# A change to a kernel

A Trainium2 kernel in Tile. Each change is traced through the code before it is run; then its result is given, and at the end why.

## The inputs

From the reference program:

~~~python
kernel_name = 'mk_flamingo_gated_d1_seqx_r4_4e5f4d'
~~~

The reference program's inputs, by name, type and shape:

~~~text
x: float32 [8, 256, 512]
ctx_2048: float32 [8, 256, 512]
mask_BxS2_bk0: bool [8, 256]
g_xattn: float32 [1]
g_ffn: float32 [1]
L0_ffn_w_router: float32 [8, 512]
L0_ffn_w_gate: float32 [8, 192, 512]
L0_ffn_w_up: float32 [8, 192, 512]
L0_ffn_w_down: float32 [8, 512, 192]
~~~

## The kernel

This version passes the check below.

~~~python
import math
from contextlib import ExitStack
import concourse.bass as bass
import concourse.tile as tile
from concourse import mybir
from concourse.masks import make_identity
from concourse._compat import with_exitstack
FP = mybir.dt.float32
I32 = mybir.dt.int32
U32 = mybir.dt.uint32
AF = mybir.ActivationFunctionType
ALU = mybir.AluOpType
AX = mybir.AxisListType
PSUM = bass.MemoryType.PSUM
DRAM = bass.MemoryType.DRAM
PE, DVE, ACT, POOL, SP = (getattr(mybir.EngineType, n) for n in ("PE", "DVE", "Activation", "Pool", "SP"))
P = 128
B, S, D, M = 8, 256, 512, 256
E, I = 8, 192
T = B * S
TT = S // P
NT = T // P
HC = D // P
MC = M // P
IH = I // 2
LT = T // P
LS = 4
NS = LS * E
ND = 2 * (LT - LS)
NQ = NS + ND
EARLY = 4
CV = 64
NP = B // 2
N0 = 4
E1 = E + 1
LG, NM, DW, RS, R2 = D, D + E, D + E1, D + E1 + 1, D + E1 + 2
XU = D + E1 + 3
XW = D + 64
EPS = 1e-5
SC = 1.0 / math.sqrt(D)
BIG = 1e30
@with_exitstack
def gated_xattn_moe(ctx: ExitStack, tc: tile.TileContext, x, xT, ctxn, ctxT, mask, maskT, g_x, g_f, wr, wgu, wd, out):
    nc = tc.nc
    const = ctx.enter_context(tc.tile_pool(name="const", bufs=1))
    wp = ctx.enter_context(tc.tile_pool(name="w", bufs=1))
    xp = ctx.enter_context(tc.tile_pool(name="x", bufs=1))
    cp = ctx.enter_context(tc.tile_pool(name="ctx", bufs=3))
    wk = ctx.enter_context(tc.tile_pool(name="work", bufs=1))
    sm_ = ctx.enter_context(tc.tile_pool(name="small", bufs=4))
    rt = ctx.enter_context(tc.tile_pool(name="route", bufs=1))
    ps = ctx.enter_context(tc.tile_pool(name="ps", bufs=8, space=PSUM))
    dr = ctx.enter_context(tc.tile_pool(name="dr", bufs=1, space=DRAM))
    apart = []
    def make(pool, size, tag, bufs, shape, name):
        if not apart:
            return pool.tile(shape, FP, tag=tag, bufs=bufs, name=name)
        key = "bank" if tag == "ps" else name.split("_")[0]
        if key not in apart[0]:
            apart[0][key] = pool.tile([P, size], FP, tag=tag, bufs=bufs, name=name)
        n = math.prod(shape[1:])
        v = apart[0][key][0:shape[0], 0:n]
        return v if len(shape) == 2 else v.rearrange("p (a b) -> p a b", a=shape[1])
    def row(shape, name):
        return make(wk, 512, "row", 12, shape, name)
    def half(shape, name):
        return make(wk, 256, "half", 8, shape, name)
    def chunks(shape, name):
        return make(wk, 512, "xT", 4, shape, name)
    def bank(shape, name):
        return make(ps, 512, "ps", 8, shape, name)
    ident = const.tile([P, P], FP, name="ident")
    make_identity(nc, ident)
    ones = const.tile([P, P], FP, name="ones")
    nc.gpsimd.memset(ones, 1.0)
    expo = const.tile([P, 1], FP, name="expo")
    nc.gpsimd.memset(expo, -0.5)
    warm = const.tile([P, 1], FP, name="warm")
    nc.scalar.activation(warm, expo, AF.Exp)
    slot = const.tile([P, CV], FP, name="slot")
    nc.gpsimd.iota(slot, pattern=[[1, CV]], base=0, channel_multiplier=0, allow_small_or_imprecise_dtypes=True)
    mval = const.tile([P, MC, P], FP, name="mval")
    nc.gpsimd.memset(mval, 0.0)
    nc.gpsimd.iota(mval[:, :, 0], pattern=[[P, MC]], base=0, channel_multiplier=1, allow_small_or_imprecise_dtypes=True)
    mk0 = const.tile([P, B, MC], FP, name="mk0")
    nc.gpsimd.memset(mk0, 0.0)
    goff = const.tile([P, NP], FP, name="goff")
    for h in range(2):
        nc.gpsimd.iota(goff[h * CV:(h + 1) * CV, :], pattern=[[2 * M, NP]], base=h * M, channel_multiplier=0,
                       allow_small_or_imprecise_dtypes=True)
    below = const.tile([P, P], FP, name="below")
    nc.gpsimd.affine_select(out=below, in_=ones, pattern=[[1, P]], compare_op=ALU.is_gt, fill=0.0,
                            base=0, channel_multiplier=-1)
    busy = const.tile([P, D], FP, name="busy")
    nc.gpsimd.memset(busy, 0.0)
    mk8 = const.tile([P, B, MC], maskT.dtype, name="mk8")
    nc.sync.dma_start(out=mk8, in_=maskT)
    xall = xp.tile([P, NT, D], FP, name="xall")
    xs = [xall[:, i, :] for i in range(NT)]
    xTs = []
    def load_x(lo, hi):
        nc.sync.dma_start(out=xall[:, lo:hi, :], in_=x[lo * P:hi * P, :].rearrange("(i p) d -> p i d", p=P))
    def load_batch(b):
        t = cp.tile([P, HC, S], FP, tag="xT", bufs=3, name=f"xT_{b}")
        nc.sync.dma_start(out=t, in_=xT[b])
        xTs.append(t)
    wr_sb = wp.tile([P, HC, E], FP, name="wr_sb")
    nc.sync.dma_start(out=wr_sb, in_=wr)
    gates = const.tile([P, 2], FP, name="gates")
    nc.sync.dma_start(out=gates[:, 0:1], in_=g_x.unsqueeze(0).broadcast_to([P, 1]))
    nc.sync.dma_start(out=gates[:, 1:2], in_=g_f.unsqueeze(0).broadcast_to([P, 1]))
    load_x(0, TT)
    load_batch(0)
    load_batch(1)
    tg = const.tile([P, 2], FP, name="tg")
    wrc = wp.tile([P, HC, P], FP, name="wrc")
    GU, DN = HC * 2 * I, 2 * D
    wgu_sb = wp.tile([P, E * GU], FP, name="wgu_sb")
    wd_sb = wp.tile([IH, E * DN], FP, name="wd_sb")
    def load_half(n):
        e, part = divmod(n, 2)
        if part == 0:
            nc.sync.dma_start(out=wgu_sb[:, e * GU:(e + 1) * GU], in_=wgu[:, e * GU:(e + 1) * GU])
        else:
            nc.sync.dma_start(out=wd_sb[:, e * DN:(e + 1) * DN], in_=wd[:, e * DN:(e + 1) * DN])
    xc_d = dr.tile([T + 1, XW], FP, name="xc_d")
    mx = rt.tile([P, NT, 8], FP, name="mx")
    ix = rt.tile([P, NT, 8], U32, name="ix")
    table = bank([P, P], "table")
    ecol = const.tile([P, 4, E], FP, name="ecol")
    lbase = const.tile([1, E], FP, name="lbase")
    ltile = const.tile([P, E], FP, name="ltile")
    lfull = const.tile([1, E], FP, name="lfull")
    bump = const.tile([1, E], FP, name="bump")
    pick = const.tile([P, NS], FP, name="pick")
    cols = const.tile([P, P], FP, name="cols")
    idt = const.tile([P, NT, 2], FP, name="idt")
    prow = const.tile([P, 1], FP, name="prow")
    spare = const.tile([P, NQ], FP, name="spare")
    rowe = const.tile([P, E], FP, name="rowe")
    qplace = const.tile([P, ND], FP, name="qplace")
    zero = const.tile([1, XW], FP, name="zero")
    xadd = const.tile([P, NT, E1], FP, name="xadd")
    prs = [[const.tile([P, 2, CV], FP, name=f"pr_{h}_{t}") for t in range(TT)] for h in range(2)]
    xrs = [wk.tile([P, TT, XW], FP, name=f"xr_{k}") for k in range(4)]
    marks = [rt.tile([P, P], FP, name=f"mark_{k}") for k in range(2)]
    sofar = [rt.tile([P, P], FP, name=f"sofar_{k}") for k in range(2)]
    cTs = [cp.tile([P, HC, P + E1], FP, name=f"cT_{k}", bufs=1) for k in range(2)]
    KEEP = {}
    spacer = const.tile([1, 1], FP, name="spacer")
    def stats(src, nm):
        st = sm_.tile([P, 6], FP, tag="st", name=f"st_{nm}")
        nc.vector.bn_stats(st, src)
        mv = sm_.tile([P, 2], FP, tag="mv", name=f"mv_{nm}")
        nc.vector.bn_aggr(mv, st)
        return mv
    def turned(src, nm):
        pt = bank([P, HC, P], f"pt_{nm}")
        for c in range(HC):
            nc.tensor.transpose(pt[:, c, :], src[:, c * P:(c + 1) * P], ident)
        dst = chunks([P, HC, P], f"xT_{nm}")
        nc.scalar.copy(dst, pt)
        return dst
    cnt = rt.tile([P, B], FP, name="cnt")
    vgt = rt.tile([P, B], FP, name="vgt")
    hide = rt.tile([P, B, CV], FP, name="hide")
    vcol = rt.tile([P, NP], FP, name="vcol")
    nvcol = rt.tile([P, NP], FP, name="nvcol")
    many = rt.tile([1, 1], I32, name="many")
    few = rt.tile([P, 1], FP, name="few")
    gid = rt.tile([P, NP], U32, name="gid")
    mpos = rt.tile([P, B, MC], FP, name="mpos")
    cns = [cp.tile([P, D], FP, name=f"cn_{p}", tag="cn", bufs=NP) for p in range(NP)]
    cws = {}
    pidx = bank([P, P + NP], "pidx")
    def m_find():
        mkf = rt.tile([P, B, MC], FP, name="mkf")
        nc.vector.tensor_copy(mkf, mk8)
        nc.vector.tensor_copy(mk0[:, :, 1], mkf[:, :, 0])
        nc.vector.tensor_scalar(mpos, mkf, -1000.0, 1000.0, ALU.mult, ALU.add)
        pm, pn = bank([P, B, MC], "pm"), bank([P, B, MC], "pn")
        nc.tensor.matmul(pm, lhsT=below, rhs=mkf, start=True, stop=False)
        nc.tensor.matmul(pm, lhsT=ones, rhs=mk0, start=False, stop=True)
        nc.tensor.matmul(pn, lhsT=ones, rhs=mkf, start=True, stop=True)
        nc.vector.tensor_tensor(mpos, mpos, pm, ALU.add)
        KEEP["pn"] = pn
    def m_hot(p):
        oh = sm_.tile([P, MC, 2, CV], FP, tag="oh", bufs=2, name=f"oh_{p}")
        nc.vector.tensor_tensor(oh, slot.unsqueeze(1).unsqueeze(1).broadcast_to([P, MC, 2, CV]),
                                mpos.rearrange("p (n h) c -> p n c h", h=2)[:, p].unsqueeze(3).broadcast_to([P, MC, 2, CV]),
                                ALU.is_equal)
        KEEP["oh", p] = oh
    def m_pick(p):
        n, oh = P if p else 1, KEEP.pop(("oh", p))
        for c in range(MC):
            nc.tensor.matmul(pidx[:, p:p + n], lhsT=oh[:, c].rearrange("p h v -> p (h v)"), rhs=mval[:, c, 0:n],
                             start=(c == 0), stop=(c == MC - 1))
    def m_fetch(p):
        nc.vector.tensor_tensor(gid[:, p:p + 1], pidx[:, p:p + 1], goff[:, p:p + 1], ALU.add)
        nc.gpsimd.indirect_dma_start(out=cns[p], out_offset=None, in_=ctxn.rearrange("b m d -> (b m) d"),
                                     in_offset=bass.IndirectOffsetOnAxis(ap=gid[:, p:p + 1], axis=0))
    def m_count():
        nc.vector.tensor_reduce(cnt, KEEP.pop("pn"), AX.X, ALU.add)
        most = rt.tile([P, 1], FP, name="most")
        nc.vector.tensor_reduce(most, cnt, AX.X, ALU.max)
        nc.vector.tensor_copy(many, most[0:1, :])
        KEEP["most"] = most
    def m_gates():
        nc.vector.tensor_scalar(few, KEEP["most"], float(CV), None, ALU.is_le)
        nc.vector.tensor_scalar(vgt, cnt, 1.0, few, ALU.min, ALU.mult)
        nc.vector.tensor_scalar(vgt, vgt, tg[:, 0:1], None, ALU.mult)
        pairs = vgt.rearrange("p (n h) -> p h n", h=2)
        for h in range(2):
            nc.vector.tensor_copy(vcol[h * CV:(h + 1) * CV, :], pairs[h * CV:(h + 1) * CV, h, :])
        nc.vector.tensor_scalar(nvcol, vcol, -1.0, None, ALU.mult)
    def r_centre():
        pw = bank([P, HC, E], "pw")
        nc.tensor.matmul(pw, lhsT=ones, rhs=wr_sb, start=True, stop=True)
        wm = rt.tile([P, E], FP, name="wm")
        nc.vector.tensor_reduce(wm, pw.rearrange("p c e -> p e c"), AX.X, ALU.add)
        nc.vector.scalar_tensor_tensor(wrc[:, :, 0:E], wm.unsqueeze(1).broadcast_to([P, HC, E]), -1.0 / D, wr_sb,
                                       ALU.mult, ALU.add)
        for t in cTs:
            nc.gpsimd.tensor_copy(t[:, :, P:P + E1], wrc[:, :, 0:E1])
    def m_mean(p):
        if p:
            KEEP["cmv", p] = stats(cns[p], f"c{p}")
        else:
            whole, total = row([P, D], "whole"), sm_.tile([P, 1], FP, name="total")
            nc.scalar.activation(whole, cns[p], AF.Copy, scale=1.0 / D, accum_out=total)
            KEEP["cmv", p] = total
    def m_centre(p):
        g = row([P, D], f"cc_{p}")
        nc.scalar.activation(g, cns[p], AF.Identity, bias=KEEP["cmv", p][:, 0:1], scale=-1.0)
        KEEP["cc", p] = g
    def m_turn(p):
        g = KEEP.pop(("cc", p))
        pt = bank([P, HC, P], f"pt_c{p}")
        for c in range(HC):
            nc.tensor.transpose(pt[:, c, :], g[:, c * P:(c + 1) * P], ident)
        nc.scalar.copy(cTs[p % 2][:, :, 0:P], pt)
    def m_route(p):
        pc = bank([P, P], f"pc_{p}")
        for c in range(HC):
            nc.tensor.matmul(pc, lhsT=cTs[p % 2][:, c, 0:P], rhs=wrc[:, c, :], start=(c == 0), stop=(c == HC - 1))
        cws[p] = sm_.tile([P, P], FP, tag="cw", bufs=2, name=f"cw_{p}")
        nc.scalar.activation(cws[p], pc, AF.Copy, scale=nvcol[:, p:p + 1])
        nc.scalar.activation(cws[p][:, E:E1], KEEP.pop(("cmv", p))[:, 0:1], AF.Copy, scale=nvcol[:, p:p + 1])
        nc.scalar.activation(cns[p], cns[p], AF.Copy, scale=vcol[:, p:p + 1])
    def m_hide(b):
        nc.gpsimd.tensor_scalar(hide[:, b, :], slot, cnt[:, b:b + 1], BIG, ALU.is_ge, ALU.mult)
    def long_way():
        cT = wgu_sb[:, 0:HC * M].rearrange("p (c m) -> p c m", c=HC)
        cn = wgu_sb[:, HC * M:HC * M + MC * D].rearrange("p (c d) -> p c d", c=MC)
        mk = rt.tile([P, M], mask.dtype, name="mk")
        one = {k: rt.tile([P, n], FP, name=k) for k, n in
               (("l_st", 6), ("l_mv", 2), ("l_rs", 1), ("l_vg", 1), ("l_nmx", 1), ("l_den", 1), ("l_ng", 1))}
        mv, rs, vg, nmx, den, ng = (one[k] for k in ("l_mv", "l_rs", "l_vg", "l_nmx", "l_den", "l_ng"))
        load_x(TT, NT)
        for b in range(B):
            nc.gpsimd.dma_start(out=mk, in_=mask[b:b + 1, :].broadcast_to([P, M]))
            nc.gpsimd.dma_start(out=cT, in_=ctxT[b])
            nc.gpsimd.dma_start(out=cn, in_=ctxn[b].rearrange("(c p) d -> p c d", p=P))
            neg = half([P, M], "ln")
            nc.vector.tensor_scalar(neg, mk, -1.0, BIG, ALU.add, ALU.mult)
            nc.vector.tensor_reduce(vg, mk, AX.X, ALU.max)
            nc.vector.tensor_mul(vg, vg, tg[:, 0:1])
            for i in range(b * TT, (b + 1) * TT):
                nc.vector.bn_stats(one["l_st"], xs[i])
                nc.vector.bn_aggr(mv, one["l_st"])
                nc.gpsimd.tensor_scalar(mv[:, 1:2], mv[:, 1:2], EPS, None, ALU.add)
                nc.gpsimd.tensor_tensor(rs, mv[:, 1:2], expo, ALU.pow)
                nc.gpsimd.tensor_tensor(ng, mv[:, 0:1], rs, ALU.mult)
                nc.gpsimd.tensor_scalar(ng, ng, -1.0, None, ALU.mult)
                xa = row([P, D], "lx")
                nc.scalar.activation(xa, xs[i], AF.Identity, bias=ng, scale=rs)
                xaT = turned(xa, "l")
                psc = bank([P, M], "psc_l")
                for c in range(HC):
                    nc.tensor.matmul(psc, lhsT=xaT[:, c, :], rhs=cT[:, c, :], start=(c == 0), stop=(c == HC - 1))
                sc = half([P, M], "ls")
                nc.vector.tensor_tensor_reduce(sc, psc, neg, -SC, BIG, ALU.add, ALU.min, nmx)
                pr = half([P, M], "lp")
                nc.scalar.activation(pr, sc, AF.Exp, bias=nmx, scale=-1.0, accum_out=den)
                nc.vector.reciprocal(den, den)
                nc.gpsimd.tensor_tensor(den, den, vg, ALU.mult)
                ppt = bank([P, MC, P], "ppt_l")
                for c in range(MC):
                    nc.tensor.transpose(ppt[:, c, :], pr[:, c * P:(c + 1) * P], ident)
                prT = half([P, MC, P], "lt")
                nc.scalar.copy(prT, ppt)
                pav = bank([P, D], "pav_l")
                for c in range(MC):
                    nc.tensor.matmul(pav, lhsT=prT[:, c, :], rhs=cn[:, c, :], start=(c == 0), stop=(c == MC - 1))
                more = row([P, D], "lm")
                nc.scalar.activation(more, pav, AF.Copy, scale=den)
                nc.vector.tensor_add(xs[i], xs[i], more)
                moreT = turned(more, "l")
                plg = bank([P, E1], "plg_l")
                for c in range(HC):
                    nc.tensor.matmul(plg, lhsT=moreT[:, c, :], rhs=wrc[:, c, 0:E1], start=(c == 0), stop=(c == HC - 1))
                nc.scalar.copy(xadd[:, i, :], plg)
    def a_stats(i):
        if i % 2 == 0:
            KEEP["mv", i // 2] = sm_.tile([P, 2, 2], FP, tag="mvp", bufs=3, name=f"mvp_{i}")
        st = sm_.tile([P, 6], FP, tag="st", name=f"st_{i}")
        nc.vector.bn_stats(st, xs[i])
        nc.vector.bn_aggr(KEEP["mv", i // 2][:, i % 2, :], st)
    def a_scale(k):
        var = KEEP.pop(("mv", k))[:, :, 1]
        nc.gpsimd.tensor_scalar(var, var, float(D), D * EPS, ALU.mult, ALU.add)
        rs = sm_.tile([P, 2], FP, tag="rs", bufs=3, name=f"rs_{k}")
        nc.gpsimd.tensor_tensor(rs, var, expo.broadcast_to([P, 2]), ALU.pow)
        KEEP["rs", k] = rs
    def a_scores(i):
        b, t = divmod(i, TT)
        p, h = divmod(b, 2)
        both = bank([P, P + E1], f"psc_{i}")
        for c in range(HC):
            nc.tensor.matmul(both, lhsT=xTs[b][:, c, t * P:(t + 1) * P], rhs=cTs[p % 2][:, c, :],
                             start=(c == 0), stop=(c == HC - 1))
        sc = sm_.tile([P, CV], FP, tag="sc", bufs=2, name=f"sc_{i}")
        top = sm_.tile([P, 1], FP, tag="top", name=f"top_{i}")
        nc.vector.tensor_tensor_reduce(sc, both[:, h * CV:(h + 1) * CV], hide[:, b, :],
                                       KEEP["rs", i // 2][:, i % 2:i % 2 + 1], 10 * BIG, ALU.add, ALU.min, top)
        den = sm_.tile([P, 1], FP, tag="den", name=f"den_{i}")
        nc.scalar.activation(prs[h][t][:, h, :], sc, AF.Exp, bias=top, scale=-1.0, accum_out=den)
        xw = sm_.tile([P, E1], FP, tag="xw", name=f"xw_{i}")
        nc.vector.tensor_add(xw, both[:, P:P + E1], xadd[:, i, :])
        KEEP["den", i], KEEP["xw", i] = den, xw
    def a_probs(i):
        b, t = divmod(i, TT)
        r = sm_.tile([P, 1], FP, tag="r", name=f"r_{i}")
        nc.vector.reciprocal(r, KEEP.pop(("den", i)))
        ppt = bank([P, 2 * P], f"ppt_{i}")
        nc.tensor.transpose(ppt[:, 0:P], prs[b % 2][t].rearrange("p h v -> p (h v)"), ident)
        prT = half([P, P], f"prT_{i}")
        nc.scalar.copy(prT, ppt[:, 0:P])
        KEEP["prT", i], KEEP["r", i], KEEP["ppt", i] = prT, r, ppt
    def a_values(i):
        p, k, t = i // TT // 2, i // 2, i % 2
        if t == 0:
            KEEP["xr", k] = xrs[k % 4]
        lg = KEEP["xr", k][:, t, LG:LG + E1]
        prT, r, pcw = KEEP.pop(("prT", i)), KEEP.pop(("r", i)), KEEP.pop(("ppt", i))[:, P:2 * P]
        nc.tensor.matmul(pcw, lhsT=prT, rhs=cws[p], start=True, stop=True, skip_group_check=True)
        pav = bank([P, D], f"pav_{i}")
        nc.tensor.matmul(pav, lhsT=prT, rhs=cns[p], start=True, stop=True)
        nc.vector.scalar_tensor_tensor(lg, pcw[:, 0:E1], r, KEEP.pop(("xw", i)), ALU.mult, ALU.add)
        nc.vector.max(mx[:, i, :], lg[:, 0:E])
        nc.vector.max_index(ix[:, i, :], mx[:, i, :], lg[:, 0:E])
        if i == NT - 1:
            f_mark(k)
        nc.vector.scalar_tensor_tensor(xs[i], pav, r, xs[i], ALU.mult, ALU.add)
    def f_centre(i):
        xr = KEEP["xr", i // 2][:, i % 2, :]
        nc.scalar.activation(xr[:, 0:D], xs[i], AF.Identity, bias=xr[:, NM:NM + 1])
    def f_square(i):
        xr = KEEP["xr", i // 2][:, i % 2, :]
        if i % 2 == 0:
            KEEP["ve", i // 2] = sm_.tile([P, 2], FP, tag="ve", bufs=3, name=f"ve_{i}")
        square = row([P, D], f"sq_{i}")
        nc.scalar.activation(square, xr[:, 0:D], AF.Square, scale=2.0 / math.sqrt(D),
                             accum_out=KEEP["ve", i // 2][:, i % 2:i % 2 + 1])
    def f_scale(k):
        ve = KEEP.pop(("ve", k))
        d = sm_.tile([P, 2], FP, tag="d", bufs=3, name=f"d_{k}")
        by = nc.vector if k == NT // 2 - 1 else nc.gpsimd
        by.tensor_scalar(ve, ve, 4.0 * EPS, None, ALU.add)
        nc.gpsimd.tensor_tensor(KEEP["xr", k][:, :, RS], ve, expo.broadcast_to([P, 2]), ALU.pow)
        by.tensor_sub(d, mx[:, 2 * k:2 * k + 2, 1], mx[:, 2 * k:2 * k + 2, 0])
        KEEP["d", k] = d
    def f_weigh(k):
        xr, d = KEEP.pop(("xr", k)), KEEP.pop(("d", k))
        for t in range(2):
            nc.scalar.activation(d[:, t:t + 1], d[:, t:t + 1], AF.Tanh, scale=xr[:, t, RS:RS + 1])
        nc.scalar.activation(xr[:, :, R2], xr[:, :, RS], AF.Square)
        nc.scalar.activation(xr[:, :, DW], d, AF.Copy, scale=tg[:, 1:2])
        nc.scalar.dma_start(out=xc_d[2 * k * P:2 * (k + 1) * P, :].rearrange("(t p) c -> p t c", p=P), in_=xr)
    def f_mark(k):
        hot = sm_.tile([P, 4, E], FP, tag="hot", bufs=2, name=f"hot_{k}")
        nc.vector.tensor_tensor(hot.rearrange("p (t k) e -> p t k e", t=2), ecol.rearrange("p (t k) e -> p t k e", t=2),
                                ix[:, 2 * k:2 * k + 2, 0:2].unsqueeze(3).broadcast_to([P, 2, 2, E]), ALU.is_equal)
        each = hot.rearrange("p (t k) e -> p t k e", t=2)
        m, a, b = marks[k % 2], sofar[k % 2], sofar[(k + 1) % 2]
        by = nc.vector if k == NT // 2 - 1 else nc.gpsimd
        by.tensor_add(m[:, 0:2 * E].rearrange("p (t e) -> p t e", t=2), each[:, :, 0, :], each[:, :, 1, :])
        by.tensor_add(a[:, E:2 * E], a[:, 0:E], m[:, 0:E])
        by.tensor_add(b[:, 0:E], a[:, E:2 * E], m[:, E:2 * E])
        KEEP["hot", k] = hot
    def f_total(k):
        total = bank([P, P], f"total_{k}")
        nc.tensor.matmul(total, lhsT=ones, rhs=sofar[(k + 1) % 2], start=True, stop=True)
        KEEP["total"] = total
    def f_rank(k):
        rank = bank([P, P], f"rank_{k}")
        nc.tensor.matmul(rank, lhsT=below, rhs=marks[k % 2], start=True, stop=False)
        nc.tensor.matmul(rank, lhsT=ones, rhs=sofar[k % 2], start=False, stop=True)
        at = sm_.tile([P, 4, E], FP, tag="at", bufs=2, name=f"at_{k}")
        nc.vector.tensor_tensor(at.rearrange("p (t k) e -> p t k e", t=2),
                                KEEP.pop(("hot", k)).rearrange("p (t k) e -> p t k e", t=2),
                                rank[:, 0:2 * E].rearrange("p (t e) -> p t e", t=2).unsqueeze(2).broadcast_to([P, 2, 2, E]),
                                ALU.mult)
        pos = sm_.tile([P, 4], I32, tag="pos", bufs=2, name=f"pos_{k}")
        with nc.allow_low_precision(reason="whole numbers under 2 ** 16"):
            nc.vector.tensor_reduce(pos, at, AX.X, ALU.add)
        high = sm_.tile([P, 4], I32, tag="high", bufs=2, name=f"high_{k}")
        nc.vector.tensor_scalar(high, pos, 7, None, ALU.arith_shift_right)
        low = sm_.tile([P, 4], FP, tag="low", bufs=2, name=f"low_{k}")
        nc.vector.scalar_tensor_tensor(low, high, -float(P), pos, ALU.mult, ALU.add)
        last = k == NT // 2 - 1
        if last:
            f_scale(k)
        at_row, at_col = row([P, 4, P], f"ar_{k}"), row([P, 4, P], f"ac_{k}")
        nc.vector.tensor_tensor(at_row, cols.unsqueeze(1).broadcast_to([P, 4, P]), high.unsqueeze(2).broadcast_to([P, 4, P]),
                                ALU.is_equal)
        for n in range(4):
            i = 2 * k + n // 2
            by = nc.vector if k >= NT // 2 - 2 and n < 2 else nc.gpsimd
            by.tensor_scalar(at_col[:, n, :], cols, low[:, n:n + 1], idt[:, i, n % 2:n % 2 + 1], ALU.is_equal, ALU.mult)
        KEEP["at", k] = at_row, at_col
    def f_table(k):
        at_row, at_col = KEEP.pop(("at", k))
        for n in range(4):
            nc.tensor.matmul(table, lhsT=at_row[:, n, :], rhs=at_col[:, n, :], start=False, stop=True, skip_group_check=True)
    def f_close():
        nc.vector.tensor_tensor(bump, lfull, KEEP["total"][0:1, 0:E], ALU.subtract)
        nc.vector.tensor_scalar(bump, bump, 0.0, None, ALU.max)
        s = sofar[EARLY // 2 % 2][0:1, 0:E]
        nc.vector.tensor_add(s, s, bump)
    def free(inst, group):
        nc.gpsimd.memset(spacer, 0.0)
        inst = inst.ins
        tc.declare_no_dep(inst, group=group, reason="other rows")
        tc.add_to_no_dep_group(group, inst)
    def constants():
        nc.gpsimd.memset(wrc, 0.0)
        nc.gpsimd.memset(wrc[:, :, E:E1], -1.0 / D)
        nc.gpsimd.iota(lbase, pattern=[[T, E]], base=0, channel_multiplier=0, allow_small_or_imprecise_dtypes=True)
        nc.gpsimd.memset(xadd, 0.0)
        nc.gpsimd.memset(zero, 0.0)
        for h in range(2):
            for t in range(TT):
                nc.gpsimd.memset(prs[h][t], 0.0)
    def more_constants():
        any_ = dict(allow_small_or_imprecise_dtypes=True)
        nc.gpsimd.iota(ecol, pattern=[[0, 4], [1, E]], base=0, channel_multiplier=0, **any_)
        for t in marks + sofar:
            nc.gpsimd.memset(t, 0.0)
        nc.gpsimd.tensor_copy(sofar[0][0:1, 0:E], lbase)
        nc.gpsimd.iota(cols, pattern=[[1, P]], base=0, channel_multiplier=0, **any_)
        nc.gpsimd.iota(idt, pattern=[[P, NT], [-2 * T, 2]], base=-T, channel_multiplier=1, **any_)
        nc.gpsimd.iota(prow, pattern=[[0, 1]], base=0, channel_multiplier=1, **any_)
        nc.gpsimd.iota(spare, pattern=[[0, NQ]], base=0, channel_multiplier=1, **any_)
        nc.gpsimd.iota(spare[:, E:NS].rearrange("p (e n) -> p e n", e=E), pattern=[[0, E], [P, LS - 1]], base=P,
                       channel_multiplier=1, **any_)
        nc.gpsimd.tensor_scalar(lfull, lbase, float(P), None, ALU.add)
        nc.gpsimd.affine_select(out=pick[:, 0:E], in_=ones[:, 0:E], pattern=[[-LT, E]], compare_op=ALU.is_equal, fill=0.0,
                                base=0, channel_multiplier=1)
        nc.gpsimd.affine_select(out=pick[:, E:NS].rearrange("p (e n) -> p e n", e=E),
                                in_=ones[:, E:NS].rearrange("p (e n) -> p e n", e=E), pattern=[[-LT, E], [-1, LS - 1]],
                                compare_op=ALU.is_equal, fill=0.0, base=-1, channel_multiplier=1)
        for t in xrs:
            nc.gpsimd.memset(t[:, :, XU:XW], 0.0)
    def no_tokens():
        nc.gpsimd.dma_start(out=xc_d[T:T + 1, :], in_=zero)
    def last_constants():
        any_ = dict(allow_small_or_imprecise_dtypes=True)
        nc.gpsimd.iota(ltile, pattern=[[-LT, E]], base=-LS, channel_multiplier=0, **any_)
        nc.gpsimd.affine_select(out=rowe, in_=ones[:, 0:E], pattern=[[-LT, E]], compare_op=ALU.is_ge, fill=0.0,
                                base=0, channel_multiplier=1)
        nc.gpsimd.affine_select(out=rowe, in_=rowe, pattern=[[LT, E]], compare_op=ALU.is_gt, fill=0.0,
                                base=LT, channel_multiplier=-1)
        nc.gpsimd.iota(qplace, pattern=[[1, ND]], base=LS, channel_multiplier=-1, **any_)
        place = rt.tile([P, E], FP, name="place")
        nc.gpsimd.iota(place, pattern=[[LT, E]], base=0, channel_multiplier=0, **any_)
        nc.gpsimd.tensor_tensor(place, place, rowe, ALU.mult)
        KEEP["place"] = place
    def place_rows():
        first = rt.tile([P, 1], FP, name="first")
        nc.vector.tensor_reduce(first, KEEP.pop("place"), AX.X, ALU.add)
        inside = rt.tile([P, 1], FP, name="inside")
        nc.vector.tensor_sub(inside, prow, first)
        nc.vector.tensor_scalar(inside, inside, float(LS), 1000.0, ALU.is_lt, ALU.mult)
        nc.vector.tensor_scalar(qplace, qplace, first, inside, ALU.add, ALU.add)
    ids = rt.tile([P, NQ], U32, name="ids")
    gids = rt.tile([P, NQ], U32, name="gids")
    eqi = rt.tile([1, ND], I32, name="eqi")
    nt_i = rt.tile([1, 1], I32, name="nt_i")
    sel = rt.tile([P, ND], FP, name="sel")
    sign = rt.tile([P, NQ], FP, name="sign")
    mixed = rt.tile([P, 2, NQ], FP, name="mixed")
    end = rt.tile([P, E], FP, name="end")
    def numbers():
        u = rt.tile([P, E], I32, name="u")
        nc.vector.tensor_scalar(u, KEEP.pop("total")[:, 0:E], float(P - 1), None, ALU.add)
        nc.vector.tensor_scalar(u, u, 7, None, ALU.arith_shift_right)
        nti = rt.tile([P, E], FP, name="nti")
        nc.vector.tensor_tensor(nti, u, ltile, ALU.add)
        nc.vector.tensor_scalar(nti, nti, 0.0, None, ALU.max)
        nc.vector.tensor_tensor_scan(end, ones[:, 0:E], nti, 0.0, ALU.mult, ALU.add)
        nc.vector.tensor_sub(nti, end, nti)
        begin = rt.tile([P, 1], FP, name="begin")
        nc.vector.tensor_mul(nti, nti, rowe)
        nc.vector.tensor_reduce(begin, nti, AX.X, ALU.add)
        nc.vector.tensor_scalar(sel, qplace, begin, None, ALU.is_equal)
        past = row([P, ND * E], "past")[0:1].rearrange("o (q e) -> o q e", q=ND)
        nc.vector.tensor_tensor(past, end[0:1].unsqueeze(1).broadcast_to([1, ND, E]),
                                cols[0:1, 0:ND].unsqueeze(2).broadcast_to([1, ND, E]), ALU.is_le)
        pn = rt.tile([1, ND], FP, name="pn")
        nc.vector.tensor_reduce(pn, past, AX.X, ALU.add)
        nc.vector.tensor_scalar(eqi, pn, float(E - 1), None, ALU.min)
        nc.vector.tensor_copy(nt_i, end[0:1, E - 1:E])
    def take_table(nm):
        KEEP["tb"] = row([P, P], f"tb_{nm}")
        nc.scalar.copy(KEEP["tb"], table)
    def read_table(by, lo, hi):
        pid = bank([P, hi - lo], f"pid_{lo}")
        nc.tensor.matmul(pid, lhsT=KEEP["tb"], rhs=by, start=True, stop=True)
        a, b = mixed[:, 0, lo:hi], mixed[:, 1, lo:hi]
        nc.vector.scalar_tensor_tensor(a, pid, 0.0, spare[:, lo:hi], ALU.is_equal, ALU.mult)
        nc.vector.tensor_scalar(b, pid, -float(T) - 0.5, 2.0 * T, ALU.is_lt, ALU.mult)
        nc.vector.scalar_tensor_tensor(a, pid, float(T), a, ALU.add, ALU.add)
        nc.vector.tensor_tensor(ids[:, lo:hi], a, b, ALU.add)
        nc.vector.tensor_scalar(gids[:, lo:hi], ids[:, lo:hi], T if lo else EARLY * P - 1, None, ALU.min)
        nc.vector.tensor_scalar(sign[:, lo:hi], b, 1.0 / T, -1.0, ALU.mult, ALU.add)
    def x_store(k):
        nc.sync.dma_start(out=out[2 * k * P:2 * (k + 1) * P, :].rearrange("(i p) d -> p i d", p=P), in_=xall[:, 2 * k:2 * k + 2, :])
    def on(f, i, n=NT):
        if 0 <= i < n:
            f(i)
    KEEP["ring"], RING = 0, 8
    def gather(q):
        k = RING if apart else KEEP["ring"]
        g = xall.rearrange("p i d -> p (i d)")[:, k * XW:(k + 1) * XW]
        if not apart:
            KEEP["ring"] = (k + 1) % RING
        src = xc_d[0:EARLY * P, :] if q < E else xc_d[:, :]
        nc.gpsimd.indirect_dma_start(out=g, out_offset=None, in_=src,
                                     in_offset=bass.IndirectOffsetOnAxis(ap=gids[:, q:q + 1], axis=0))
        KEEP["xg", q] = g
    def turn(q):
        KEEP["xgT", q] = turned(KEEP["xg", q], f"g{q}")
    def span(w, at, n):
        return w[:, at:at + n] if isinstance(at, int) else w[:, bass.ds(at, n)]
    def gate_up(q):
        if q < NS:
            v = KEEP["own", q] = q if q < E else (q - E) // (LS - 1)
        else:
            v = nc.values_load(eqi[0:1, q - NS:q - NS + 1], engines=[PE], min_val=0, max_val=E - 1,
                               skip_runtime_bounds_check_because="a count of comparisons, at most E - 1")
        KEEP["v", q] = v
        xgT = KEEP.pop(("xgT", q))
        pgu = bank([P, 2 * I], f"pgu_{q}")
        for c in range(HC):
            nc.tensor.matmul(pgu, lhsT=xgT[:, c, :], rhs=span(wgu_sb, v * GU + c * 2 * I, 2 * I),
                             start=(c == 0), stop=(c == HC - 1))
        xg = KEEP["xg", q]
        th = half([P, I], f"th_{q}")
        nc.scalar.activation(th, pgu[:, 0:I], AF.Tanh, scale=xg[:, RS:RS + 1])
        nc.vector.scalar_tensor_tensor(th, th, 1.0, pgu[:, 0:I], ALU.add, ALU.mult)
        h = half([P, I], f"h_{q}")
        nc.vector.scalar_tensor_tensor(h, th, xg[:, R2:R2 + 1], pgu[:, I:2 * I], ALU.mult, ALU.mult)
        KEEP["h", q] = h
    def flip(q):
        h = KEEP.pop(("h", q))
        pht = bank([IH, 2, P], f"pht_{q}")
        for k in range(2):
            nc.tensor.transpose(pht[:, k, :], h[:, k * IH:(k + 1) * IH], ident)
        hT = half([IH, 2, P], f"hT_{q}")
        nc.vector.tensor_copy(hT, pht)
        KEEP["hT", q] = hT
    def down(q):
        hT, v = KEEP.pop(("hT", q)), KEEP.pop(("v", q))
        py = bank([P, D], f"py_{q}")
        for k in range(2):
            nc.tensor.matmul(py, lhsT=hT[:, k, :], rhs=span(wd_sb, v * DN + k * D, D),
                             start=(k == 0), stop=(k == 1))
        y, xg = row([P, D], f"y_{q}"), KEEP.pop(("xg", q))
        w = sm_.tile([P, 1], FP, tag="w", name=f"w_{q}")
        nc.vector.tensor_scalar(w, xg[:, DW:DW + 1], sign[:, q:q + 1], tg[:, 1:2], ALU.mult, ALU.add)
        nc.scalar.activation(y, py, AF.Copy, scale=w)
        inst = nc.gpsimd.indirect_dma_start(out=out[:, :], out_offset=bass.IndirectOffsetOnAxis(ap=ids[:, q:q + 1], axis=0),
                                            in_=y, in_offset=None, compute_op=ALU.add)
        if E - 1 <= q < NS:
            free(inst, f"e{KEEP['own', q]}")
    AHEAD = 4
    order = [*range(E - 1)]
    for e in range(E):
        if e == E - 1:
            order.append(e)
        order += [E + e * (LS - 1) + n for n in range(LS - 1)]
        if e in (1, 2, 3, 5)[:N0]:
            order.append(NS + sum(q >= NS for q in order))
    def at(f, s):
        if 0 <= s < len(order):
            f(order[s])
    def step(s):
        at(gather, s + AHEAD)
        at(gate_up, s)
        at(flip, s - 1)
        at(turn, s + 2)
        at(down, s - 2)
    def more_tiles():
        v = nc.values_load(nt_i[0:1, 0:1], engines=[PE, DVE, ACT, POOL, SP], min_val=0, max_val=ND,
                           skip_runtime_bounds_check_because="tiles that the lists fill")
        with tc.If(v > N0):
            apart.append({})
            for q in range(NS + N0, NQ):
                for f in (gather, turn, gate_up, flip, down):
                    f(q)
            apart.clear()
    with tc.manual_schedule(engines={PE, DVE, ACT, POOL, SP}):
        tc.mark_branch_hint_location("long", engines=[PE])
        m_find()
        m_hot(0)
        m_pick(0)
        m_fetch(0)
        m_count()
        nc.scalar.activation(tg, gates, AF.Tanh)
        constants()
        a_stats(0)
        a_stats(1)
        a_scale(0)
        r_centre()
        m_hide(0)
        idle = bank([P, D], "idle")
        for n in range(3):
            nc.tensor.matmul(idle, lhsT=ones, rhs=busy, start=True, stop=True)
        v = nc.values_load(many[0:1, 0:1], engines=[PE, DVE, ACT, POOL, SP], min_val=0, max_val=M,
                           skip_runtime_bounds_check_because="rows of a memory")
        with tc.If(v > CV, label="long") as cmp:
            apart.append({})
            long_way()
        apart.clear()
        with cmp.Else():
            nc.scalar.copy(xs[TT][:, 0:1], cns[0][:, 0:1])
            load_x(TT, 2 * TT)
            load_x(2 * TT, NT // 2)
            load_x(NT // 2, NT)
        load_batch(2)
        m_mean(0)
        m_centre(0)
        m_turn(0)
        m_gates()
        for s in range(NT + 2):
            odd = s % 2
            p, part = divmod(s, 4)
            on(a_probs, s - 1)
            if s == EARLY + 2:
                f_close()
            if s in (NT - 2, NT - 1):
                for n in range(2):
                    gather(order[2 * (s - NT + 2) + n])
            on(f_centre, s - 2)
            if s:
                on(a_stats, s + 3)
                if not odd:
                    on(a_scale, (s + 2) // 2, NT // 2)
            if s != 1:
                on(a_scores, s)
            if s == 0:
                m_hot(1)
                m_hot(2)
                for b in range(1, B):
                    m_hide(b)
                more_constants()
                a_scores(1)
                m_route(0)
                m_pick(1)
                a_stats(2)
                m_fetch(1)
                a_stats(3)
                a_scale(1)
            if 1 <= s < NP - 1:
                m_pick(s + 1)
                m_fetch(s + 1)
                if s + 2 < NP:
                    m_hot(s + 2)
            on(f_square, s - 2)
            if odd:
                on(f_rank, (s - 3) // 2, NT // 2)
            if s == EARLY + 3:
                read_table(pick[:, 0:E], 0, E)
            on(a_values, s - 1)
            if s == NT:
                turn(order[0])
            if s == 1:
                nc.tensor.matmul(table, lhsT=ones[0:1, :], rhs=zero[:, 0:P], start=True, stop=True)
            if odd:
                on(f_weigh, (s - 5) // 2, NT // 2 - 1)
            else:
                on(f_scale, (s - 4) // 2, NT // 2 - 1)
                on(f_mark, (s - 2) // 2, NT // 2 - 1)
                on(f_table, (s - 4) // 2, NT // 2 - 1)
            if s == NT - 4:
                last_constants()
            if s == NT - 2:
                place_rows()
            if s == EARLY + 1:
                f_total(EARLY // 2 - 1)
            if s == EARLY + 2:
                take_table("early")
            if s == 3:
                no_tokens()
            if s == NT + 1:
                turn(order[1])
                f_weigh(NT // 2 - 1)
                step(0)
                f_table(NT // 2 - 1)
                take_table("all")
                step(1)
                read_table(pick[:, E:NS], E, NS)
                step(2)
                f_total(NT // 2 - 1)
                step(3)
                numbers()
                step(4)
                read_table(sel, NS, NQ)
            if part == (1 if p else 2) and p + 1 < NP:
                m_mean(p + 1)
                m_centre(p + 1)
            if part == (2 if p else 3) and p + 1 < NP:
                m_turn(p + 1)
            if part == 0 and 0 < p < NP:
                m_route(p)
            if not odd:
                on(x_store, (s - 2) // 2, NT // 2)
            if not odd and 3 <= (s + 4) // 2 < B:
                load_batch((s + 4) // 2)
            if 2 <= s < 2 + E:
                load_half(s - 2)
            if s == NT:
                for n in range(E, 2 * E):
                    load_half(n)
        for n in range(5, len(order) + 2):
            step(n)
        more_tiles()
def kernel(x, ctx_2048, mask_BxS2_bk0, g_xattn, g_ffn, L0_ffn_w_router, L0_ffn_w_gate, L0_ffn_w_up, L0_ffn_w_down):
    import numpy as np
    import concourse.bacc as bacc
    from concourse.bass_utils import run_bass_kernel_spmd
    x, ctxn, mask, g_x, g_f, wr, wg, wu, wd = (np.asarray(a) for a in (
        x, ctx_2048, mask_BxS2_bk0, g_xattn, g_ffn, L0_ffn_w_router, L0_ffn_w_gate, L0_ffn_w_up, L0_ffn_w_down))
    c = np.ascontiguousarray
    wgu = np.concatenate([wg, wu], axis=1)
    arrays = {
        "x": c(x.reshape(T, D)),
        "xT": c(x.reshape(B, S, HC, P).transpose(0, 3, 2, 1)),
        "ctxn": c(ctxn),
        "ctxT": c(ctxn.reshape(B, M, HC, P).transpose(0, 3, 2, 1)),
        "mask": c(mask),
        "maskT": c(mask.reshape(B, MC, P).transpose(2, 0, 1)),
        "g_x": c(g_x),
        "g_f": c(g_f),
        "wr": c(wr.reshape(E, HC, P).transpose(2, 1, 0)),
        "wgu": c(wgu.reshape(E, 2 * I, HC, P).transpose(3, 0, 2, 1).reshape(P, E * HC * 2 * I)),
        "wd": c(wd.reshape(E, D, 2, IH).transpose(3, 0, 2, 1).reshape(IH, E * 2 * D)),
    }
    nc = bacc.Bacc("TRN2", target_bir_lowering=False, num_devices=1, dynamic_dma_scratch_size=2048)
    args = [nc.dram_tensor(k, a.shape, mybir.dt.from_np(a.dtype), kind="ExternalInput").ap() for k, a in arrays.items()]
    args.append(nc.dram_tensor("out", (T + LS * P, D), FP, kind="ExternalOutput").ap())
    with tile.TileContext(nc) as tc:
        gated_xattn_moe(tc, *args)
    r = run_bass_kernel_spmd(nc, [arrays], core_ids=[0])
    return r.results[0]["out"][:T].reshape(B, S, D)
~~~

## The check

Each version is built for the chip and then run in the instruction-level simulator with its race detector on. The run must end, and the outputs must be finite and agree with the reference within bounds. A version can fail by a data race, a semaphore race, a deadlock, NaN or inf, wrong values, a read of memory that it has not written, or a refusal by the build. The simulator fills memory that was never written with NaN and refuses most reads of bytes that still belong to an earlier tile. Tile gives a tile its slot at its first write; tiles of one tag take their slots in the order in which the code first writes them, while other ready work may be reordered; a deadlock over slots is found when the kernel is built.

## Change 1, to the kernel above

~~~diff
--- before.py
+++ after.py
@@ -383,7 +383,7 @@
                                 ix[:, 2 * k:2 * k + 2, 0:2].unsqueeze(3).broadcast_to([P, 2, 2, E]), ALU.is_equal)
         each = hot.rearrange("p (t k) e -> p t k e", t=2)
         m, a, b = marks[k % 2], sofar[k % 2], sofar[(k + 1) % 2]
-        by = nc.vector if k == NT // 2 - 1 else nc.gpsimd
+        by = nc.vector if k >= NT // 2 - 2 else nc.gpsimd
         by.tensor_add(m[:, 0:2 * E].rearrange("p (t e) -> p t e", t=2), each[:, :, 0, :], each[:, :, 1, :])
         by.tensor_add(a[:, E:2 * E], a[:, 0:E], m[:, 0:E])
         by.tensor_add(b[:, 0:E], a[:, E:2 * E], m[:, E:2 * E])
@@ -529,7 +529,7 @@
     def on(f, i, n=NT):
         if 0 <= i < n:
             f(i)
-    KEEP["ring"], RING = 0, 8
+    KEEP["ring"], RING = 0, 12
     def gather(q):
         k = RING if apart else KEEP["ring"]
         g = xall.rearrange("p i d -> p (i d)")[:, k * XW:(k + 1) * XW]
@@ -584,7 +584,7 @@
                                             in_=y, in_offset=None, compute_op=ALU.add)
         if E - 1 <= q < NS:
             free(inst, f"e{KEEP['own', q]}")
-    AHEAD = 4
+    AHEAD = 6
     order = [*range(E - 1)]
     for e in range(E):
         if e == E - 1:
@@ -595,8 +595,13 @@
     def at(f, s):
         if 0 <= s < len(order):
             f(order[s])
+    KEEP["next"], KEEP["known"] = 0, E - 2
+    def fetch(upto):
+        while KEEP["next"] <= min(upto, KEEP["known"]):
+            gather(order[KEEP["next"]])
+            KEEP["next"] += 1
     def step(s):
-        at(gather, s + AHEAD)
+        fetch(s + AHEAD)
         at(gate_up, s)
         at(flip, s - 1)
         at(turn, s + 2)
@@ -649,9 +654,6 @@
             on(a_probs, s - 1)
             if s == EARLY + 2:
                 f_close()
-            if s in (NT - 2, NT - 1):
-                for n in range(2):
-                    gather(order[2 * (s - NT + 2) + n])
             on(f_centre, s - 2)
             if s:
                 on(a_stats, s + 3)
@@ -677,6 +679,8 @@
                 m_fetch(s + 1)
                 if s + 2 < NP:
                     m_hot(s + 2)
+            if part == (2 if p else 3) and p + 1 < NP:
+                m_centre(p + 1)
             on(f_square, s - 2)
             if odd:
                 on(f_rank, (s - 3) // 2, NT // 2)
@@ -711,6 +715,7 @@
                 take_table("all")
                 step(1)
                 read_table(pick[:, E:NS], E, NS)
+                KEEP["known"] = len(order) - 1
                 step(2)
                 f_total(NT // 2 - 1)
                 step(3)
@@ -719,8 +724,7 @@
                 read_table(sel, NS, NQ)
             if part == (1 if p else 2) and p + 1 < NP:
                 m_mean(p + 1)
-                m_centre(p + 1)
-            if part == (2 if p else 3) and p + 1 < NP:
+            if part == 3 and p + 1 < NP:
                 m_turn(p + 1)
             if part == 0 and 0 < p < NP:
                 m_route(p)
@@ -733,6 +737,8 @@
             if s == NT:
                 for n in range(E, 2 * E):
                     load_half(n)
+            if NT - 2 <= s <= NT:
+                fetch(2 * (s - NT + 2) + 1)
         for n in range(5, len(order) + 2):
             step(n)
         more_tiles()
~~~

### Trace

1. The hunks in order.
 - `f_mark`: `by` becomes `nc.vector` for k = 6 as well as 7. Touches `marks`, `sofar`, `hot`.
 - `RING` goes from 8 to 12. Touches column ranges of `xall`, and the slot `k = RING` used under `apart`.
 - `AHEAD` goes from 4 to 6.
 - `fetch` is added, with `KEEP["next"]` and `KEEP["known"]`, and `step` calls it in place of `at(gather, ...)`.
 - The four gathers at the head of s = 14 and 15 go.
 - `m_centre(p + 1)` moves to `part == (2 if p else 3)`, before `f_square`. Tag "row".
 - `known` is raised after `read_table(pick[:, E:NS], E, NS)`.
 - `m_turn(p + 1)` moves to `part == 3`. Tag "ps", tiles `cTs`.
 - `fetch(2 * (s - NT + 2) + 1)` is added at the end of s = 14, 15, 16.

2. `f_mark(6)` on the Vector engine. It runs at s = 14 from `on(f_mark, (s - 2) // 2, NT // 2 - 1)`. The three adds take `each`, `a`, `m`, all fp32 SBUF tiles starting at partition 0. The operands are legal, and both inputs share a start quadrant, which is the condition the Trainium skill's Vector page gives for avoiding its cross-quadrant hang. With k = 6, `a = sofar[0]` and `b = sofar[1]`. The earlier writer of `sofar[0][:, 0:E]` is `f_mark(5)` on GpSimd, and `f_rank(6)` at s = 15 reads `marks[0]` and `sofar[0]` on TensorE. These are ordinary tile accesses, so the cross-engine waits are generated. `f_mark(7)` then reads `sofar[1]`, written by k = 6 on the same engine; tile tracking covers that read as well. No stale operand here.

3. Bounds of the larger ring. XW = 512 + 64 = 576, and `xall` has 16 * 512 = 8192 columns. Slot 11 covers 6336 to 6911. Under `apart`, k = 12 covers 6912 to 7487. Both lie below 8192, and slot 12 overlaps no ring slot. No tile grows, so there is no space question.

4. Do gathers overwrite token rows that are still needed? Slots 0 and 1 cover columns 0 to 1151, that is `xs[0]` to `xs[2]`; slots 2 and 3 reach 2303, in `xs[4]`; slots 4 and 5 reach 3455, in `xs[6]`. They are issued at the ends of s = 14, 15 and 16.
 The last users of `xs[i]` are `f_centre(i)` at s = i + 2 and `x_store(i // 2)` at s = 2 * (i // 2) + 2. For `xs[6]` both come at s = 8. Slot 6, at s = 17, covers 3456 to 4031, in `xs[6]` and `xs[7]`, stored at s = 8.
 Slot 11 reaches `xs[13]`, whose `f_centre` is at s = 15 and store at s = 14. Slot 12 reaches `xs[14]`: centre at s = 16, store at s = 16. All those users precede the gather in the code, so their releases are tracked on the overlapping range of `xall`.

5. Can an `xg` slot be overwritten before `down` has used it? Gather index n is issued by step(n - 6). Its slot was last used by index n - 12, whose `down` is in step(n - 10). That is four steps earlier. For n = 12: slot 0, issued in step(6), while `down(0)` was in step(2). For n = 35: issued in step(29), `down(23)` in step(25). Closed by the program order, with tracked reads of `xg[:, RS]`, `R2` and `DW`.

6. Are the indices written before the gathers read them? The order list is 0..6, then 8, 9, 10, then 11, 12, 13, then 32, and so on, of length 8 + 24 + 4 = 36. `known` starts at E - 2 = 6, so before the raise only order indices 0 to 6, queries 0 to 6, may be fetched. Their `gids` come from `read_table(pick[:, 0:E], 0, E)` at s = 7.
 step(0) calls fetch(6) and issues index 6; step(1) calls fetch(7) and is held at 6. After `read_table(pick[:, E:NS], E, NS)` known is 35, and step(2) calls fetch(8), issuing 7 and 8, which are queries 8 and 9. step(3) issues 9 and step(4) issues 10, query 11.
 The first query at or above NS is at index 13, fetched in step(7), after `read_table(sel, NS, NQ)`, which follows step(4). Later such queries come later. No `gids` column is read unwritten.

7. Are the gathered rows written? Queries under E read `xc_d[0:512]`, stored by `f_weigh(0)` and `f_weigh(1)` at s = 5 and 7. Queries from E on read the whole of `xc_d`; `f_weigh(7)` precedes `step(0)` at s = 17, and row T comes from `no_tokens` at s = 3. The pad columns XU to XW are set in `more_constants`. The reads are of written bytes.

8. Does every `turn` find its gather? `turn(order[0])` is at s = 16, gathered at the end of s = 14. `turn(order[1])` is at s = 17, likewise gathered at s = 14. step(s) turns index s + 2 after the fetch up to s + 6. While held at 6, step(1) turns index 3. step(4) turns 6, step(5) turns 7, fetched in step(2). `KEEP["xg", q]` exists each time. The last fetch is bounded by 35, so `order[36]` is never indexed.

9. The moved centring. m_mean(1) is at s = 2, m_centre(1) at s = 3 before `f_square`, m_turn(1) at the end of s = 3, m_route(1) at s = 4. For p = 1: mean at s = 5, centre at s = 6, turn at s = 7, route at s = 8. For p = 2: 9, 10, 11, 12. Each `KEEP` entry is set before its use, and `cns[p]` is scaled only in m_route, after the centring has read it.

10. Does the later turn reach the scores in time? `m_turn(2)` at s = 7 writes `cTs[0][:, :, 0:P]`; `a_scores(8)` at s = 8 reads it. The previous readers, `a_scores(0)` to `a_scores(3)` and `m_route(0)`, are long past. At s = 4 to 7 the scores read `cTs[1]`. The parity holds for `m_turn(3)` at s = 11 too.

11. Slots and queues. A "row" tile `cc` now lives from s = 6 to s = 7; beside it stand one `sq` per trip and two `at` tiles every second trip, well under 12. At the turn in s = 7 the banks `ppt_6`, `psc_7`, `rank_2`, `pid_0` and `pav_6` all have readers already issued, with `table` held; pt_c2 gets a bank without waiting on a later instruction. On GpSimd the new gathers wait only for stores, `f_weigh` transfers and vector writes that stand earlier in the code, so no wait cycle forms. The Trainium skill does not say how a 2048-byte scratch treats two more gathers in flight; nothing printed makes it a fault.

12. Weighing. The riskiest new access is the gather at index 7 or beyond, whose `gids` are late; the cap `KEEP["known"] = E - 2`, raised only after the `read_table` line, closes it, and index 13 falls after the last table. The column reuse of `xall` is closed by the s = 2k + 2 stores. The forecast is that the version passes, with a small residue for descriptor scratch.

Verdict before the run: it passes the check (chance of passing: 86 in 100).

### Result

The version passed the check.

## Why change 1 passed

A near version read memory that it had not written, or went out of bounds:

~~~text
RuntimeError: Attempt to read data for sbuf tensor gids_171 (id: 71) accessed memory that's uninitialized
~~~

From that version to this one:

~~~diff
--- before.py
+++ after.py
@@ -596,6 +596,11 @@
         if 0 <= s < len(order):
             f(order[s])
+    KEEP["next"], KEEP["known"] = 0, E - 2
+    def fetch(upto):
+        while KEEP["next"] <= min(upto, KEEP["known"]):
+            gather(order[KEEP["next"]])
+            KEEP["next"] += 1
     def step(s):
-        at(gather, s + AHEAD)
+        fetch(s + AHEAD)
         at(gate_up, s)
         at(flip, s - 1)
@@ -711,4 +716,5 @@
                 step(1)
                 read_table(pick[:, E:NS], E, NS)
+                KEEP["known"] = len(order) - 1
                 step(2)
                 f_total(NT // 2 - 1)
@@ -733,6 +739,5 @@
                     load_half(n)
             if NT - 2 <= s <= NT:
-                for n in range(2):
-                    gather(order[2 * (s - NT + 2) + n])
+                fetch(2 * (s - NT + 2) + 1)
         for n in range(5, len(order) + 2):
             step(n)
~~~

The change could most easily break at the index of an early gather. `gather(q)` reads `gids[:, q:q + 1]`. Before `read_table(pick[:, E:NS], E, NS)` only columns 0 to 7 are written, by `read_table(pick[:, 0:E], 0, E)`. `order` begins 0 to 6, then 8, 9, 10, so index 7 is query 8. With `AHEAD = 6`, `step(1)` looks ahead to index 7 and stands before that table read.

`KEEP["next"], KEEP["known"] = 0, E - 2` caps `fetch` at index 6. `KEEP["known"] = len(order) - 1` lifts the cap only after the read; `step(2)` then issues indices 7 and 8. Index 13, query 32, goes out in `step(7)`, after `read_table(sel, NS, NQ)`.

The near version had `at(gather, s + AHEAD)` instead, so `step(1)` gathered query 8 from an unwritten column. The message names uninitialized `gids`; it does not name the column, which is likely 8. With `AHEAD = 4` the starting kernel reached index 7 in `step(3)`, after the read.

The rule comes from the check and the message: the index bytes that a gather reads must be written before they are read. A writer later in the code cannot serve an earlier read.

The trace in hindsight. Step 6 decided it: it found the cap, ran `step(0)` to `step(4)`, and placed index 13 in `step(7)`; the near version's message confirms that risk. Step 11 is false where it says new gathers "wait only for stores, `f_weigh` transfers and vector writes". A gather into a reused `xall` range also waits for its readers: `f_centre` on the Scalar engine, and, on a second trip round the ring, the transposes of `turn` on TensorE, the Tanh in `gate_up` and the reads of `R2` and `DW` on the Vector engine. All stand earlier in the code, so no cycle follows. Step 11 also leaves out a "row" tile: `tb_early`, written by `take_table("early")` at s = 6 and read by `read_table` at s = 7, stands beside `cc_2`; the count stays under 12. Step 12 credits the reuse of `xall` to the stores alone, but for an odd i the last reader of `xs[i]` is `f_centre(i)`, one trip after the store. Step 5's "Gather index n is issued by step(n - 6)" does not hold for indices 0 to 5, fetched at s = 14 to 16, or for index 7, issued by `step(2)`; it holds for the reused slots, n from 12. The scratch doubt in step 11 is settled for the checker; a chip run is not run.

To carry over. When a prefetch distance grows, list for each early step which index column it reads, following the real issue order, and check that the column's write comes earlier in the code.
